# Expert feed-forward loop: transposes of gathered rows run three tiles ahead, with four XIT slots and four PSUM slices for psXI

A Trainium2 kernel in raw Bass, reviewed for correctness before it was run.

## The reference

~~~python
import numpy as np
import jax
import jax.numpy as jnp
def _softmax(x, axis=-1):
    return jax.nn.softmax(x, axis=axis)
def _gelu(x):
    return jax.nn.gelu(x, approximate=True)
def _silu(x):
    return jax.nn.silu(x)
def _sigmoid(x):
    return jax.nn.sigmoid(x)
def _layernorm(x, axis=-1, eps=1e-05):
    m = jnp.mean(x, axis=axis, keepdims=True)
    v = jnp.var(x, axis=axis, keepdims=True)
    return (x - m) / jnp.sqrt(v + eps)
def _scatter_add(tgt, idx, src, axis=0):
    return tgt.at[idx].add(src)
def _segment_sum(src, seg, n):
    return jax.ops.segment_sum(src, seg, n)
kernel_name = 'mk_hybrid_d1_jaxref_r8_fb163c'
def setup_inputs(seed: int=0):
    np.random.seed(seed)
    _w = jnp.asarray
    def _L0_attn_a_setup():
        import math
        import jax, jax.numpy as jnp
        import numpy as np
        B, S, D, H = (2, 256, 128, 16)
        HD = D // H
        key = jax.random.key(seed)
        k1, k2, k3 = jax.random.split(key, 3)
        h = jax.random.normal(k1, (B, S, D), dtype=jnp.float32)
        Wqvk = jax.random.normal(k2, (D, 3 * D), dtype=jnp.float32) * (1.0 / math.sqrt(D))
        Wo = jax.random.normal(k3, (D, D), dtype=jnp.float32) * (1.0 / math.sqrt(D))
        return {'h': h, 'Wqvk': Wqvk, 'Wo': Wo}
    _L0_attn_a_in = _L0_attn_a_setup()
    def _L0_attn_b_setup():
        import jax, jax.numpy as jnp
        import numpy as np
        D_MODEL = 128
        N_HEADS = 16
        D_LATENT = 32
        HEAD_DIM = D_MODEL // N_HEADS
        def apply_rope(x):
            B, T, H, D = x.shape
            inv_freq = 1.0 / 10000.0 ** (jnp.arange(0, D, 2, dtype=jnp.float32) / D)
            t = jnp.arange(T, dtype=jnp.float32)
            freqs = t[:, None] * inv_freq[None, :]
            sin_f = jnp.sin(freqs)[None, :, None, :]
            cos_f = jnp.cos(freqs)[None, :, None, :]
            x1, x2 = jnp.split(x, 2, axis=-1)
            return jnp.concatenate([x1 * cos_f - x2 * sin_f, x1 * sin_f + x2 * cos_f], axis=-1)
        key = jax.random.key(seed)
        ks = jax.random.split(key, 10)
        B, T = (4, 512)
        s = lambda fan_in: 1.0 / np.sqrt(fan_in)
        return {'x': jax.random.normal(ks[0], (B, T, D_MODEL), dtype=jnp.float32), 'Wq': jax.random.normal(ks[1], (D_MODEL, D_MODEL), dtype=jnp.float32) * s(D_MODEL), 'bq': jnp.zeros((D_MODEL,), jnp.float32), 'Wdown': jax.random.normal(ks[2], (D_MODEL, D_LATENT), dtype=jnp.float32) * s(D_MODEL), 'bdown': jnp.zeros((D_LATENT,), jnp.float32), 'Wup': jax.random.normal(ks[3], (D_LATENT, 2 * D_MODEL), dtype=jnp.float32) * s(D_LATENT), 'bup': jnp.zeros((2 * D_MODEL,), jnp.float32), 'Wout': jax.random.normal(ks[4], (D_MODEL, D_MODEL), dtype=jnp.float32) * s(D_MODEL), 'bout': jnp.zeros((D_MODEL,), jnp.float32)}
    _L0_attn_b_in = _L0_attn_b_setup()
    def _L0_ffn_setup():
        import jax, jax.numpy as jnp
        import numpy as np
        from jax import lax
        D_MODEL = 128
        D_FF = 512
        NUM_EXPERTS = 24
        TOP_K = 2
        key = jax.random.key(seed)
        ks = jax.random.split(key, 7)
        s1 = 1.0 / np.sqrt(D_MODEL)
        s2 = 1.0 / np.sqrt(D_FF)
        x = jax.random.normal(ks[0], (2, 128, D_MODEL), dtype=jnp.float32)
        gate_w = jax.random.uniform(ks[1], (D_MODEL, NUM_EXPERTS), jnp.float32, -s1, s1)
        gate_b = jax.random.uniform(ks[2], (NUM_EXPERTS,), jnp.float32, -s1, s1)
        w1 = jax.random.uniform(ks[3], (NUM_EXPERTS, D_MODEL, D_FF), jnp.float32, -s1, s1)
        b1 = jax.random.uniform(ks[4], (NUM_EXPERTS, D_FF), jnp.float32, -s1, s1)
        w2 = jax.random.uniform(ks[5], (NUM_EXPERTS, D_FF, D_MODEL), jnp.float32, -s2, s2)
        b2 = jax.random.uniform(ks[6], (NUM_EXPERTS, D_MODEL), jnp.float32, -s2, s2)
        return {'x': x, 'gate_w': gate_w, 'gate_b': gate_b, 'w1': w1, 'b1': b1, 'w2': w2, 'b2': b2}
    _L0_ffn_in = _L0_ffn_setup()
    _d = {'L0_attn_a_h': _L0_attn_a_in['h'], 'L0_attn_a_Wqvk': _L0_attn_a_in['Wqvk'], 'L0_attn_a_Wo': _L0_attn_a_in['Wo'], 'L0_attn_b_Wq': _L0_attn_b_in['Wq'], 'L0_attn_b_bq': _L0_attn_b_in['bq'], 'L0_attn_b_Wdown': _L0_attn_b_in['Wdown'], 'L0_attn_b_bdown': _L0_attn_b_in['bdown'], 'L0_attn_b_Wup': _L0_attn_b_in['Wup'], 'L0_attn_b_bup': _L0_attn_b_in['bup'], 'L0_attn_b_Wout': _L0_attn_b_in['Wout'], 'L0_attn_b_bout': _L0_attn_b_in['bout'], 'L0_ffn_gate_w': _L0_ffn_in['gate_w'], 'L0_ffn_gate_b': _L0_ffn_in['gate_b'], 'L0_ffn_w1': _L0_ffn_in['w1'], 'L0_ffn_b1': _L0_ffn_in['b1'], 'L0_ffn_w2': _L0_ffn_in['w2'], 'L0_ffn_b2': _L0_ffn_in['b2']}
    _x0 = _d['L0_attn_a_h']
    _d['L0_attn_a_h'] = jax.random.normal(jax.random.fold_in(jax.random.key(seed), 1), (8, 512, 128), dtype=_x0.dtype)
    del _x0
    return _d
def reference(L0_attn_a_h, L0_attn_a_Wqvk, L0_attn_a_Wo, L0_attn_b_Wq, L0_attn_b_bq, L0_attn_b_Wdown, L0_attn_b_bdown, L0_attn_b_Wup, L0_attn_b_bup, L0_attn_b_Wout, L0_attn_b_bout, L0_ffn_gate_w, L0_ffn_gate_b, L0_ffn_w1, L0_ffn_b1, L0_ffn_w2, L0_ffn_b2):
    def _L0_attn_a_ref(h, Wqvk, Wo):
        import math
        import jax, jax.numpy as jnp
        import numpy as np
        B, S, D, H = (2, 256, 128, 16)
        HD = D // H
        b, s, d = h.shape
        qvk = (h @ Wqvk).reshape(b, s, 3, H, HD)
        q, v, k = (qvk[:, :, 0], qvk[:, :, 1], qvk[:, :, 2])
        scores = jnp.einsum('bshi,bthi->bsth', q, k)
        mask = jnp.where(jnp.arange(s)[None, :] > jnp.arange(s)[:, None], jnp.float32(-jnp.inf), jnp.float32(0.0))
        scores = scores + mask[None, :, :, None]
        scores = scores / math.sqrt(d)
        weights = jax.nn.softmax(scores, axis=2)
        wv = jnp.einsum('bsth,bthi->bshi', weights, v).reshape(b, s, d)
        return wv @ Wo
    def _L0_attn_b_ref(x, Wq, bq, Wdown, bdown, Wup, bup, Wout, bout):
        import jax, jax.numpy as jnp
        import numpy as np
        D_MODEL = 128
        N_HEADS = 16
        D_LATENT = 32
        HEAD_DIM = D_MODEL // N_HEADS
        def apply_rope(x):
            B, T, H, D = x.shape
            inv_freq = 1.0 / 10000.0 ** (jnp.arange(0, D, 2, dtype=jnp.float32) / D)
            t = jnp.arange(T, dtype=jnp.float32)
            freqs = t[:, None] * inv_freq[None, :]
            sin_f = jnp.sin(freqs)[None, :, None, :]
            cos_f = jnp.cos(freqs)[None, :, None, :]
            x1, x2 = jnp.split(x, 2, axis=-1)
            return jnp.concatenate([x1 * cos_f - x2 * sin_f, x1 * sin_f + x2 * cos_f], axis=-1)
        B, T, D = x.shape
        H, Dh = (N_HEADS, HEAD_DIM)
        q = x @ Wq + bq
        kv_latent = x @ Wdown + bdown
        kv = kv_latent @ Wup + bup
        q = q.reshape(B, T, H, Dh)
        kv = kv.reshape(B, T, H, 2 * Dh)
        k, v = jnp.split(kv, 2, axis=-1)
        q = apply_rope(q)
        k = apply_rope(k)
        att = jnp.einsum('bthd,btgd->bthg', q, k) / jnp.sqrt(jnp.float32(Dh))
        att = jax.nn.softmax(att, axis=-1)
        out = jnp.einsum('bthg,btgd->bthd', att, v)
        out = out.reshape(B, T, D)
        return out @ Wout + bout
    def _L0_ffn_ref(x, gate_w, gate_b, w1, b1, w2, b2):
        import jax, jax.numpy as jnp
        import numpy as np
        from jax import lax
        D_MODEL = 128
        D_FF = 512
        NUM_EXPERTS = 24
        TOP_K = 2
        gate_scores = jnp.einsum('bsd,de->bse', x, gate_w) + gate_b
        topk_val, topk_idx = lax.top_k(gate_scores, TOP_K)
        sparse_gates = jax.nn.softmax(topk_val, axis=-1)
        combine = jnp.sum(jax.nn.one_hot(topk_idx, NUM_EXPERTS, dtype=x.dtype) * sparse_gates[..., None], axis=-2)
        h = jax.nn.gelu(jnp.einsum('bsd,edf->besf', x, w1) + b1[None, :, None, :], approximate=False)
        y = jnp.einsum('besf,efd->besd', h, w2) + b2[None, :, None, :]
        out = jnp.einsum('bse,besd->bsd', combine, y)
        return out + x
    x = L0_attn_a_h
    x = x + _L0_attn_a_ref(_layernorm(x, axis=-1), L0_attn_a_Wqvk, L0_attn_a_Wo)
    x = x + _L0_ffn_ref(_layernorm(x, axis=-1), L0_ffn_gate_w, L0_ffn_gate_b, L0_ffn_w1, L0_ffn_b1, L0_ffn_w2, L0_ffn_b2)
    x = x + _L0_attn_b_ref(_layernorm(x, axis=-1), L0_attn_b_Wq, L0_attn_b_bq, L0_attn_b_Wdown, L0_attn_b_bdown, L0_attn_b_Wup, L0_attn_b_bup, L0_attn_b_Wout, L0_attn_b_bout)
    x = x + _L0_ffn_ref(_layernorm(x, axis=-1), L0_ffn_gate_w, L0_ffn_gate_b, L0_ffn_w1, L0_ffn_b1, L0_ffn_w2, L0_ffn_b2)
    return x
_drawn_inputs = setup_inputs
def setup_inputs(seed=0):
    import zlib
    import numpy as np
    out = dict(_drawn_inputs(seed))
    spreads = {'L0_attn_b_bq': (0.0, 0.47),
     'L0_attn_b_bdown': (0.0, 0.423),
     'L0_attn_b_bup': (0.0, 0.306),
     'L0_attn_b_bout': (0.0, 0.1)}
    factors = {'L0_ffn_b1': 5.13, 'L0_ffn_b2': 3.699}
    for name, (base, spread) in spreads.items():
        noise = np.random.default_rng([zlib.crc32(name.encode()), seed]).standard_normal(out[name].shape)
        drawn = base * np.exp(spread * noise) if base else spread * noise
        out[name] = jnp.asarray(drawn.astype(out[name].dtype))
    for name, factor in factors.items():
        out[name] = (out[name] * factor).astype(out[name].dtype)
    return out
~~~

## The kernel before

This version passed the check below.

Parts that the change does not touch are left out, as marked.

~~~python
import math
from contextlib import ExitStack
import concourse.bass as bass
from concourse import mybir
F32 = mybir.dt.float32
BF16 = mybir.dt.bfloat16
I32 = mybir.dt.int32
ALU = mybir.AluOpType
ACT = mybir.ActivationFunctionType
AX = mybir.AxisListType
P = 128
D = 128
BATCH, SEQ = 8, 512
TILES = BATCH * SEQ // P
TPB = SEQ // P
H, HD = 16, 8
QUADS = H // 4
UNITS = BATCH * QUADS
STEPS = 10
LAG = 15
AHEAD = 6
SPLIT_AHEAD = 2
PT_SLOTS = 2 * STEPS
QS_RING, KT_RING, V_RING = 4, 4, 12
RING = 2 * TPB
EPS = 1e-5
NEG = -1e30
SLOTS = 6
HEADW = 64
HALF = 64
K48 = SLOTS * HD
LATENT = 32
NE, FF = 24, 512
FC = FF // P
GT = 4
TOKENS = TILES * P
REGION = TOKENS + P
DUMMY = NE * REGION
ROW_W = D + 2
STEP = 8
READ_AT = 4
WEIGHTS_AHEAD = 3
SPIN_TURNED, SPIN_QUERIES, SPIN_EXPS = 2, 2, 18
ROW_TILES = STEP * -(-((2 * TOKENS - NE) // P + NE) // STEP)
GROUPS = TILES // GT
CELLS = GROUPS * NE
HEAD = CELLS - NE - 1
def last_tile_of(g):
    return (2 * (g + 1) * GT * P + NE * (P - 1)) // P - 1
def fetch_at(g):
    return last_tile_of(g) + STEP
def combine_at(g):
    return last_tile_of(g) + 6
def send_at(g):
    return fetch_at(g) + 9
W2_EXPERTS = 6
NOWHERE = 2 * 2 * TOKENS
def hybrid_layer(nc, h, Wqvk, Wo, gate_w, gate_b, w1, w2pack, b1, b2, Wq, bq, Wdown, bdown, Wup, bup, Wout, bout, out):
    ctx = ExitStack()
    with ctx:
        def sb(name, shape, dt=F32):
            return ctx.enter_context(nc.sbuf_tensor(name, shape, dt))
        def ps(name, shape, dt=F32):
            return ctx.enter_context(nc.psum_tensor(name, shape, dt))
        def sem(name):
            return ctx.enter_context(nc.semaphore(name))
        X = sb("X", [P, TILES, D])
        NHALF = sb("NHALF", [P, GT])
        ONE = sb("ONE", [P, 1])
        IDF = sb("IDF", [P, P])
        IDB = sb("IDB", [P, P], BF16)
        LA = sb("LA", [P, 2, P], BF16)
        RA = sb("RA", [P, HALF], BF16)
        LB = sb("LB", [P, 2, P], BF16)
        RB = sb("RB", [P, HALF], BF16)
        WQ = sb("WQ", [D, 3 * D])
        WO = sb("WO", [D, D])
        XN = sb("XN", [P, D])
        ZB = sb("ZB", [P, SEQ], BF16)
        XT = sb("XT", [D, P])
        QK = sb("QK", [P, 2, 2, QUADS, TPB, 4 * HD])
        R1 = sb("R1", [P, 2, D])
        QS = sb("QS", [P, QS_RING, 4 * TPB, HEADW], BF16)
        KS = sb("KS", [P, 2, 4 * TPB, HEADW], BF16)
        QT = sb("QT", [P, 2, 2, TPB, P], BF16)
        QT2 = sb("QT2", [P, 2, 2, TPB, P], BF16)
        KT = sb("KT", [P, KT_RING, 2, TPB, P], BF16)
        V = sb("V", [P, V_RING, H, HD + 1])
        PX = sb("PX", [P, 2, 4, 4])
        NMP = sb("NMP", [P, 2, 2, TPB, 4])
        NM, NMH = NMP[:, :, 0], NMP[:, :, 1]
        PT = sb("PT", [P, PT_SLOTS, SEQ])
        OS = sb("OS", [P, 2, SEQ])
        RS = sb("RS", [P, 4 * TPB])
        WV = sb("WV", [P, TPB, D])
        WVT = sb("WVT", [D, TPB, P])
        XG = sb("XG", [P, 2, GT, 2, ROW_W])
        XGT = sb("XGT", [D, GT, P])
        spent_qk = QK[:, :, :, :, :, :].rearrange("p b i q t c -> p (b i q t c)")
        spent_o = OS[:, :, :].rearrange("p a t -> p (a t)")
        spent_wv = WV[:, :, :].rearrange("p t c -> p (t c)")
        XS = spent_wv[:, 0:2 * D].rearrange("p (a d) -> p a d", a=2)
        XST = spent_wv[:, 2 * D:4 * D].rearrange("p (a t) -> p a t", a=2)
        GW = sb("GW", [D, NE])
        GB = sb("GB", [P, NE])
        ONER = sb("ONER", [1, P])
        UT = sb("UT", [P, P], BF16)
        ONESB = sb("ONESB", [P, P], BF16)
        STAT = sb("STAT", [P, GT, 6])
        MEAN = sb("MEAN", [P, RING, 2])
        RSD = sb("RSD", [P, RING])
        SHIFT = sb("SHIFT", [P, RING])
        STG = sb("STG", [P, GT, 6])
        MEG = sb("MEG", [P, GT, 2])
        RSG = sb("RSG", [P, GT])
        SHG = sb("SHG", [P, GT])
        RSG1 = sb("RSG1", [P, GT])
        IOTA_E = sb("IOTA_E", [P, NE])
        IOTA_J = sb("IOTA_J", [ROW_TILES, 1])
        DEST = sb("DEST", [P, TILES, 2], I32)
        FIRST = sb("FIRST", [P, GT, NE])
        RANKS = sb("RANKS", [P, GT, NE])
        MSK = sb("MSK", [P, GT, NE], BF16)
        TOP = sb("TOP", [P, 2, GT])
        TDIF = sb("TDIF", [P, GT])
        EXPD = sb("EXPD", [P, GT])
        EXP1 = sb("EXP1", [P, GT])
        RUNS = sb("RUNS", [P, GROUPS + 1, NE])
        POS = sb("POS", [P, 2, GT, 2], I32)
        spent_kt = KT[0:ROW_TILES, :, :, :, :].rearrange("p r g t c -> p (r g t c)").bitcast(F32)
        def scratch(at, n):
            return spent_kt[:, at:at + n]
        TK = scratch(0, CELLS + NE)
        TI = spent_kt.bitcast(I32)[:, CELLS + NE:2 * (CELLS + NE)]
        TN, TEND = scratch(2 * (CELLS + NE), CELLS), scratch(3 * CELLS + 2 * NE, CELLS)
        TV, TDV = scratch(4 * CELLS + 2 * NE, CELLS + 1), scratch(5 * CELLS + 3 * NE, CELLS)
        TSUM = scratch(6 * CELLS + 3 * NE, 2 * CELLS)
        DE = sb("DE", [P, CELLS])
        ERB = sb("ERB", [ROW_TILES, 2])
        ERF = sb("ERF", [ROW_TILES, 2])
        EJ = sb("EJ", [1, ROW_TILES], I32)
        RJ = sb("RJ", [1, ROW_TILES], I32)
        B1 = sb("B1", [P, NE * FC])
        W2 = sb("W2", [P, NE, FC * D])
        B2R = sb("B2R", [P, NE * D])
        YB = sb("YB", [P, 2, D])
        XI = sb("XI", [P, STEP, ROW_W])
        XI_I, XG_I = (x.bitcast(I32) for x in (XI[:, :, :], XG[:, :, :, :, :]))
        XIT = sb("XIT", [D, 2, P])
        weights = PT[:, :, :].rearrange("p s t -> p (s t)")
        in_keys = weights[:, 0:STEP * FF]
        W1 = in_keys.rearrange("p (a n) -> p a n", a=STEP)
        HT = QT[:, :, :, :, :].rearrange("p a g s t -> p (a g s t)").bitcast(F32).rearrange("p (a c t) -> p a c t", a=2, c=FC)
        WARM = sb("WARM", [P, 1])
        SETTLE = sb("SETTLE", [P, 1])
        Y = sb("Y", [P, 4, D])
        ahead_of_last = weights[:, 8 * FF:16 * FF].rearrange("p (a k t d) -> p a k t d", a=4, k=2, t=GT)
        of_last = weights[:, 4 * FF:6 * FF].rearrange("p (k t d) -> p k t d", k=2, t=GT)
        def arrived(g):
            return of_last if g == GROUPS - 1 else ahead_of_last[:, g % 4]
        f_w_in = sem("f_w_in")
        f_const = sem("f_const")
        f_empty = [sem(f"f_empty{i}") for i in range(GROUPS // 2)]
        f_refill = sem("f_refill")
        f_stat = sem("f_stat")
        f_var = sem("f_var")
        f_pow = sem("f_pow")
        f_rstd = sem("f_rstd")
        r_stat = sem("r_stat")
        r_var = sem("r_var")
        r_g1 = sem("r_g1")
        r_g2 = sem("r_g2")
        r_pow = sem("r_pow")
        r_rstd = sem("r_rstd")
        r_more = sem("r_more")
        f_eps = sem("f_eps")
        r_eps = sem("r_eps")
        bf_pow = sem("bf_pow")
        br_pow = sem("br_pow")
        r_xg = sem("r_xg")
        r_xg2 = sem("r_xg2")
        r_xadd = sem("r_xadd")
        r_xT = sem("r_xT")
        r_xTc = sem("r_xTc")
        r_lg = sem("r_lg")
        r_link = sem("r_link")
        r_mask = sem("r_mask")
        r_top = sem("r_top")
        r_exp = sem("r_exp")
        r_number = sem("r_number")
        r_rank = sem("r_rank")
        r_pos = sem("r_pos")
        r_gate = sem("r_gate")
        r_scat = [sem(f"r_scat{i}") for i in range(2)]
        e_link = sem("e_link")
        e_flat = sem("e_flat")
        e_turned = sem("e_turned")
        w2_in = sem("w2_in")
        b2_in = sem("b2_in")
        f_biased = sem("f_biased")
        e_settled = sem("e_settled")
        e_tables = sem("e_tables")
        f_load = [sem(f"f_load{i}") for i in range(STEP)]
        f_xiT = sem("f_xiT")
        f_xit = sem("f_xit")
        f_up = sem("f_up")
        f_gelu = sem("f_gelu")
# ... lines 208 to 213 left out
        rows_in = nc.dram_tensor("rows_in", [(NE + 1) * REGION, ROW_W], F32, kind="Internal").ap()
        rows_out = nc.dram_tensor("rows_out", [2 * TOKENS, D], F32, kind="Internal").ap()
        rows_out_v = rows_out.rearrange("(k t p) d -> p k t d", p=P, k=2)
        R_LINKS = 15
        E_HEAD, E_LINKS = 15, 26
        BQ_W = sb("BQ_W", [D, D])
        BQ_B = sb("BQ_B", [1, D])
        BD_W = sb("BD_W", [D, LATENT])
        BD_B = sb("BD_B", [LATENT, 1])
        BU_W = sb("BU_W", [LATENT + 1, 2 * D])
        BO_W = sb("BO_W", [D, D])
        BO_B = sb("BO_B", [1, D])
        LT = sb("LT", [LATENT + 1, 2, P])
        QKR = in_keys[:, 0:16 * D].rearrange("p (a b h d) -> p a b h d", a=RING, b=2, h=H)
        VB = spent_qk[:, 0:8 * D].rearrange("p (a h d) -> p a h d", a=RING, h=H)
        PROD = weights[:, 8 * FF:16 * FF].rearrange("p (a h g d) -> p a h g d", a=2, h=H, g=H)
        ATT = spent_qk[:, 12 * D:16 * D].rearrange("p (a h g) -> p a h g", a=2, h=H)
        AMX = sb("AMX", [P, 2, H])
        spent_qs = QS[:, :, :, :].rearrange("p r t c -> p (r t c)").bitcast(F32)
        PROD2 = [x.rearrange("p (g h d) -> p g h d", g=H, h=H) for x in (weights[:, 16 * FF:20 * FF], spent_qs)]
        ASUM = sb("ASUM", [P, H])
        ARS = sb("ARS", [P, 2, H])
        BWV = spent_o[:, 4 * D:6 * D].rearrange("p (a d) -> p a d", a=2)
        BWVT = spent_o[:, 6 * D:8 * D].rearrange("p (a t) -> p a t", a=2)
        b_w_in = sem("b_w_in")
        b_const = sem("b_const")
        b_xs = sem("b_xs")
        b_xsT = sem("b_xsT")
        b_xst = sem("b_xst")
        b_ql = sem("b_ql")
        b_lat = sem("b_lat")
        b_kv = sem("b_kv")
        b_qk = sem("b_qk")
        b_v = sem("b_v")
        b_prod = sem("b_prod")
        b_att = sem("b_att")
        b_max = sem("b_max")
        b_ex = sem("b_ex")
        b_p2 = sem("b_p2")
        b_red2 = sem("b_red2")
        b_sum = sem("b_sum")
        b_rs = sem("b_rs")
        b_wv = sem("b_wv")
        b_wvT = sem("b_wvT")
        b_wvt = sem("b_wvt")
        b_o = sem("b_o")
        b_x = sem("b_x")
        banks = [ps(f"bank{i}", [P, SEQ]) for i in range(8)]
        psA, psB = banks[0:2], banks[2:4]
        psO, psM = banks[4], banks[5]
        psT = banks[6][:, :].bitcast(BF16).rearrange("p (g s t) -> p g s t", g=2, s=TPB)
        psG = banks[7]
        def choice(at, *shape):
            n = math.prod(shape)
            x = psG[:, at:at + n]
            return x if len(shape) == 1 else x.rearrange("p (a b) -> p a b", a=shape[0])
        LG, CAND = choice(0, GT, NE), choice(9 * NE, GT, NE)
        O1H = [FIRST, choice(13 * NE, GT, NE)]
        TOP2, IDX, POSF = choice(17 * NE, GT), choice(GT * NE, GT), choice(GT * NE, GT, 2)
        psXI, psH, psY = banks[0:2], banks[2:4], banks[4:6]
        psP, psF, psS = banks[0:2], banks[2], banks[4:6]
        EX = [banks[i][:, 0:H * H].rearrange("p (h g) -> p h g", h=H) for i in (3, 6)]
        x_in = [sem(f"x_in{b}") for b in range(BATCH)]
        w_in = sem("w_in")
        const_a = sem("const_a")
        const_ready = sem("const_ready")
        xn_done = sem("xn_done")
        xT_done = sem("xT_done")
        xT_copied = sem("xT_copied")
        qkv_done = sem("qkv_done")
        qk_copied = sem("qk_copied")
        v_copied = sem("v_copied")
        hi_done = sem("hi_done")
        mid_done = sem("mid_done")
        r1_done = sem("r1_done")
        parts_done = sem("parts_done")
        qT_done = sem("qT_done")
        kT_done = sem("kT_done")
        q2T_done = sem("q2T_done")
        qT_copied = sem("qT_copied")
        kT_copied = sem("kT_copied")
        q2T_copied = sem("q2T_copied")
        scoresA_done = sem("scoresA_done")
        max_done = sem("max_done")
        m_hi_done = sem("m_hi_done")
        nm_done = sem("nm_done")
        m_done = sem("m_done")
        scoresB_done = sem("scoresB_done")
        exp_done = sem("exp_done")
        pv_done = sem("pv_done")
        o_copied = sem("o_copied")
        oT_done = sem("oT_done")
        rs_done = sem("rs_done")
        wv_done = sem("wv_done")
        wvT_done = sem("wvT_done")
        wvT_copied = sem("wvT_copied")
        wo_done = sem("wo_done")
        x1_done = sem("x1_done")
        out_sent = sem("out_sent")
        const_v = sem("const_v")
        zeros_in = sem("zeros_in")
        h_v = h.rearrange("b (t p) d -> p (b t) d", p=P)
        out_v = out.rearrange("b (t p) d -> p (b t) d", p=P)
        block = ctx.enter_context(nc.Block())
        def wait(eng, semaphore, n):
            if not isinstance(n, int) or n > 0:
                eng.wait_ge(semaphore, n)
        def exists(T):
            return not isinstance(T, int) or 0 <= T < TILES
        def routed(n):
            return not isinstance(n, int) or 0 <= n < TILES // GT
        STATS_J = {5: 0, 6: 1, 7: 2, 8: 3, 10: 4, 11: 5}
        NORM_J = {13: 0, 14: 1, 17: 2, 18: 3}
        TURN_J, COPY_J, SECOND_J, LOGITS_J, EXP_J, RANKS_J = 20, 21, 22, 23, 35, 36
        TOP_J = {24: 0, 25: 1, 26: 2, 27: 3, 28: 4, 29: 5, 30: 6, 31: 7, 32: 8, 33: 9, 34: 10, 35: 11}
        ROWS_J = {37: 0, 38: 1, 40: 2, 41: 3}
        SENDS = {11: ((0, 0), (0, 1), (1, 0)), 12: ((1, 1), (2, 0)), 13: ((2, 1), (3, 0), (3, 1))}
        LN_J = {2: 0, 4: 1, 5: 2, 6: 3, 8: 4, 10: 5}
# ... lines 332 to 342 left out
        def ffn_consts_pool(pool):
# ... lines 344 to 346 left out
            pool.memset(ONER[:, :], 1.0).then_inc(f_const, 1)
            pool.memset(XI[:, :, :], 0.0).then_inc(f_const, 1)
            pool.iota(IOTA_E[:, :], pattern=[[1, NE]], base=0, channel_multiplier=0,
                      allow_small_or_imprecise_dtypes=True).then_inc(f_const, 1)
# ... lines 351 to 361 left out
        def empty_rows(sp, ph, c):
            places = rows_in.rearrange("(e r) w -> e r w", r=REGION)
            chunk = P * STEP
            for e in range(0, NE, 6):
                sp.dma_start(places[e:e + 6, c * chunk:(c + 1) * chunk, :].rearrange("e (p a) w -> p e (a w)", p=P),
                             XI[:, :, :].rearrange("p a w -> p (a w)").unsqueeze(1).broadcast_to([P, 6, STEP * ROW_W])
                             ).then_inc(f_empty[c], 16)
            if c == GROUPS // 2 - 1:
                sp.dma_start(places[:, TOKENS:REGION, :].rearrange("e p w -> p e w")[:, 0:NE],
                             XI[:, 0:1, :].broadcast_to([P, NE, ROW_W])).then_inc(f_empty[c], 16)
                if ph == 0:
                    sp.dma_start(rows_in[DUMMY:DUMMY + P, :], XI[:, 0, :]).then_inc(f_empty[c], 16)
        def emptied(eng, ph, c):
            last = c == GROUPS // 2 - 1
# ... lines 376 to 459 left out
        def route_transpose(pe, n, par):
            pe.wait_ge(r_xg, n + 1)
            wait(pe, r_pos, n)
            for t in range(GT):
                mm = pe.transpose(psG[:, t * P:(t + 1) * P], XG[:, par, t, 0, 0:D], IDF[:, :])
            mm.then_inc(r_xT, 1)
        def route_copy(act, n):
            act.wait_ge(r_xT, n + 1)
# ... lines 468 to 471 left out
        def route_logits(pe, n):
            pe.wait_ge(r_xTc, n + 1)
            for t in range(GT):
                mm = pe.matmul(psG[:, t * NE:(t + 1) * NE], XGT[:, t, :], GW[:, :], start=True, stop=True)
            mm.then_inc(r_lg, 1)
        def linker(dve, done, base):
            count = [0]
# ... lines 479 to 516 left out
        def route_ranks(pe, n):
# ... lines 518 to 520 left out
            for b in range(GT):
                mm = pe.matmul(ranks[:, b + 1:GT + 1], ONESB[:, :], MSK[:, b:b + 1, :].broadcast_to([P, GT - b, NE]),
                               start=False, stop=(b == GT - 1), skip_group_check=True)
            mm.then_inc(r_rank, 1)
        def route_rows(dve, n, par, i):
            wait(dve, r_link, R_LINKS * n + 12 + min(i, 3))
# ... lines 527 to 656 left out
        def experts_sp(sp, ph):
            base = ph * ROW_TILES
            sp.wait_ge(e_tables, ph + 1)
            def load_weights(j, u):
                e = tile_number(j, 0)
                sp.dma_start(W1[:, u, :], w1[bass.ds(e, 1), :, :].rearrange("a p n -> (a p) n")).then_inc(f_load[u], 16)
            def load_rows(j, u):
                r = tile_number(j, 1)
                sp.dma_start(XI[:, u, :], rows_in[bass.ds(r, P), :]).then_inc(f_load[u], 16)
            def load(j, u):
                if j == 0:
# ... lines 668 to 694 left out
            if ph == 0:
                fetch(sp, ph, GROUPS - 1, 1)
                sp.wait_ge(f_refill, 2)
                for c in range(GROUPS // 2):
                    empty_rows(sp, 1, c)
            if ph == 1:
                for g in range(GROUPS - 1):
                    if send_at(g) >= ROW_TILES:
                        send_tiles(g * GT, (g + 1) * GT)
                send_tiles(TILES - GT, TILES - 2)
                send_tiles(TILES - 2, TILES)
        def experts_pool(pool, ph):
            base = ph * ROW_TILES
            def body(j, u):
                pool.wait_ge(f_y, base + j + 1)
                wait(pool, e_settled, base + j)
                pool.tensor_tensor(SETTLE[:, 0:1], ONE[:, :], ONE[:, :], ALU.mult).then_inc(e_settled, 1)
                pool.indirect_dma_start(out=rows_out, out_offset=bass.IndirectOffsetOnAxis(ap=XI_I[:, u, D + 1:D + 2], axis=0),
                                        in_=Y[:, u % 4, :], in_offset=None, bounds_check=2 * TOKENS - 1,
                                        oob_is_err=False).then_inc(f_ys[u], 16)
                for g in range(2):
                    if ph == 0 and j == combine_at(g) + 10:
                        group_power(pool, GROUPS + g, g)
            over_rows(body)
            if ph == 0:
                for i in range(STEP):
                    pool.wait_ge(f_ys[i], 16 * (ROW_TILES // STEP))
                pool.memset(XI[:, :, :], 0.0).then_inc(f_refill, 1)
                pool.wait_ge(f_refill, 1)
                pool.iota(XI_I[:, :, D + 1], pattern=[[0, STEP]], base=NOWHERE, channel_multiplier=0).then_inc(f_refill, 1)
        def experts_act(act, ph):
            base = ph * ROW_TILES
            act.activation(WARM[:, :], ONE[:, :], ACT.Gelu)
            act.wait_ge(e_tables, ph + 1)
            act.wait_ge(w2_in, 16 * (NE // W2_EXPERTS + 1))
            def gelu(j, u):
                e = tile_number(j)
                act.wait_ge(f_up, base + j + 1)
                for c in range(FC):
                    a = act.activation(HT[:, u % 2, c, :], psH[u % 2][:, c * P:(c + 1) * P], ACT.Gelu,
                                       bias=B1[:, bass.ds(e * FC + c, 1)])
                a.then_inc(f_gelu, 1)
            over_rows(gelu, read_ahead(act, f"act_expert{ph}", (EJ, NE - 1)))
            if ph == 1:
                for i in range(STEP):
                    act.wait_ge(f_ys[i], 16 * (ROW_TILES // STEP) * (ph + 1))
                fetch(act, ph, GROUPS - 1, 1)
        def experts_pe(pe, ph):
            base = ph * ROW_TILES
            def turn(j, u):
                pe.wait_ge(f_load[u], per_buffer(ph, j, 2))
                pe.transpose(psXI[u % 2][:, 0:P], XI[:, u, 0:D], IDF[:, :]).then_inc(f_xiT, 1)
            def up(j, u):
                pe.wait_ge(f_xit, base + j + 1)
                for c in range(FC):
                    mm = pe.matmul(psH[u % 2][:, c * P:(c + 1) * P], W1[:, u, c * P:(c + 1) * P], XIT[:, u % 2, :],
                                   start=True, stop=True)
                mm.then_inc(f_up, 1)
            def down(j, u):
                e = tile_number(j)
                if j + 1 >= ROW_TILES:
                    pe.wait_ge(f_y, base + j - 1)
                pe.wait_ge(f_gelu, base + j + 1)
                for c in range(FC):
                    mm = pe.matmul(psY[u % 2][:, 0:D], HT[:, u % 2, c, :],
                                   W2[:, bass.ds(e, 1), c * D:(c + 1) * D].rearrange("p a d -> p (a d)"),
                                   start=(c == 0), stop=(c == FC - 1))
                mm.then_inc(f_down, 1)
            def body(j, u):
                if j + 1 < ROW_TILES:
                    up(j + 1, (u + 1) % STEP)
                if j + 2 < ROW_TILES:
                    turn(j + 2, (u + 2) % STEP)
                down(j, u)
            pe.wait_ge(e_flat, ph + 1)
            for i in range(2):
                mm = pe.matmul(psG[0:1, i * P:i * P + ROW_TILES], ERF[:, i:i + 1], IDF[0:ROW_TILES, 0:ROW_TILES],
                               start=True, stop=True)
            mm.then_inc(e_turned, 1)
            pe.wait_ge(e_tables, ph + 1)
            pe.wait_ge(w2_in, 16 * (NE // W2_EXPERTS + 1))
            turn(0, 0)
            turn(1, 1)
            up(0, 0)
            over_rows(body, read_ahead(pe, f"pe_expert{ph}", (EJ, NE - 1)))
        def add_fetched(dve, ph, g, half):
            y = arrived(g)[:, :, 2 * half:2 * half + 2]
            if half == 0:
                dve.wait_ge(f_yc[g], 32 * (ph + 1))
            dve.tensor_tensor(y[:, 0], y[:, 0], y[:, 1], ALU.add).then_inc(f_ysum, 1)
        def add_to_tokens(dve, ph, g, half):
            dve.wait_ge(f_ysum, 2 * (ph * GROUPS + g) + half + 1)
            x = tiles_at(X, GT * g + 2 * half, 2)
            dve.tensor_tensor(x, x, arrived(g)[:, 0, 2 * half:2 * half + 2], ALU.add).then_inc(f_done, 1)
        def combine(dve, ph, g, step):
            (add_fetched, add_to_tokens)[step % 2](dve, ph, g, step // 2)
        def experts_dve(dve, ph):
            base = ph * ROW_TILES
            def xi_copy(j, u):
                dve.wait_ge(f_xiT, base + j + 1)
                dve.tensor_copy(XIT[:, u % 2, :], psXI[u % 2][:, 0:P]).then_inc(f_xit, 1)
            def gated(j, u):
                e = tile_number(j)
                dve.wait_ge(f_down, base + j + 1)
                dve.tensor_tensor(YB[:, u % 2, :], psY[u % 2][:, 0:D], B2R[:, bass.ds(e * D, D)], ALU.add).then_inc(f_biased, 1)
                sent_before(dve, ph, j, 4)
                dve.wait_ge(f_biased, base + j + 1)
                dve.tensor_scalar(Y[:, u % 4, :], YB[:, u % 2, :], XI[:, u, D:D + 1], None, ALU.mult).then_inc(f_y, 1)
            def body(j, u):
                if j + 2 < ROW_TILES:
                    xi_copy(j + 2, (u + 2) % STEP)
                gated(j, u)
                for g in range(GROUPS - 1):
                    step = j - combine_at(g)
                    if g == 0 and step == 0:
                        dve.wait_ge(r_xadd, GROUPS * (ph + 1))
                    if 0 <= step < 4:
                        combine(dve, ph, g, step)
                    if ph == 0 and g < 2:
                        if step == 4:
                            dve.wait_ge(f_done, 2 * (g + 1))
                        for i in ((0,), (1,), (2, 3, 4, 5))[step - 4] if 4 <= step < 7 else ():
                            group_stats(dve, GROUPS + g, GT * g, g, i)
                        if step == 7:
                            add_eps(dve, GROUPS + g, MEAN[:, g * GT:(g + 1) * GT, :], f_var, f_eps)
            dve.wait_ge(b2_in, 16)
            dve.wait_ge(e_tables, ph + 1)
            xi_copy(0, 0)
            xi_copy(1, 1)
            over_rows(body, read_ahead(dve, f"dve_expert{ph}", (EJ, NE - 1)))
            for step in range(4):
                combine(dve, ph, GROUPS - 1, step)
        def over_eights(slot):
            for T in range(-3, TILES + 3 * GT):
                slot(T, T % RING, T // GT)
        def attb_load(sp):
            for dst, src in ((BQ_W[:, :], Wq), (BQ_B[:, :], bq), (BD_W[:, :], Wdown), (BD_B[:, :], bdown),
                             (BU_W[0:LATENT, :], Wup), (BU_W[LATENT:LATENT + 1, :], bup), (BO_W[:, :], Wout),
                             (BO_B[:, :], bout)):
                sp.dma_start(dst, src).then_inc(b_w_in, 16)
        def attb_pool(pool):
            def products(T, s):
                par, heads = s % 2, H // 4
                q, k = (QKR[:, s, i] for i in range(2))
                pool.wait_ge(b_qk, 2 * (T + 1))
                wait(pool, b_att, T - 1)
                for a in range(0, H, heads):
                    pool.tensor_tensor(PROD[:, par, a:a + heads], q[:, a:a + heads].unsqueeze(2).broadcast_to([P, heads, H, HD]),
                                       k.unsqueeze(1).broadcast_to([P, heads, H, HD]), ALU.mult).then_inc(b_prod, 1)
            def slot(T, s, g):
                if exists(T + 1):
                    products(T + 1, (s + 1) % RING)
                if s % GT == 0 and 2 <= g + 1 < GROUPS:
                    group_power(pool, GROUPS + g + 1, (g + 1) % 2)
                if s % GT == 3 and routed(g - 1):
                    route_power(pool, GROUPS + g - 1)
                if s % GT == 0 and routed(g - 2):
                    route_numbers(pool, GROUPS + g - 2, g % 2, GT * (g - 2))
                if s % GT == 1 and routed(g - 3):
                    route_settle(pool, GROUPS + g - 3)
                if s % GT == 1 and routed(g - 3) and g >= GROUPS:
                    rows = [(t, k) for t in range(GT) for k in range(2)]
                    route_send(pool, GROUPS + g - 3, (g - 3) % 2, rows)
                if s % GT > 0 and routed(g - 3) and g < GROUPS:
                    rows = (((0, 0), (0, 1), (1, 0)), ((1, 1), (2, 0), (2, 1)), ((3, 0), (3, 1)))[s % GT - 1]
                    route_send(pool, GROUPS + g - 3, (g - 3) % 2, rows)
            pool.wait_ge(f_done, 2 * (GROUPS - 1))
            over_eights(slot)
        def attb_pe(pe):
            def turn_in(T, s):
                pe.wait_ge(b_xs, T + 1)
                wait(pe, b_v, T - 1)
                pe.transpose(psP[s % 2][:, 0:P], XS[:, s % 2, :], IDF[:, :]).then_inc(b_xsT, 1)
                if T < 4:
                    spin(pe, psF, SPIN_EXPS if T == 3 else SPIN_TURNED)
            def queries(T, s):
                ps_ = psP[s % 2]
                pe.wait_ge(b_xst, T + 1)
                pe.matmul(ps_[:, 0:D], XST[:, s % 2, :], BQ_W[:, :], start=True, stop=False)
                pe.matmul(ps_[:, 0:D], ONER[:, :], BQ_B[:, :], start=False, stop=True)
# ... lines 875 to 880 left out
            def turn_out(T, s):
                pe.wait_ge(b_wv, T + 1)
                wait(pe, b_x, T)
                pe.transpose(psF[:, 0:P], BWV[:, s % 2, :], IDF[:, :]).then_inc(b_wvT, 1)
            def project_out(T, s):
                pe.wait_ge(b_wvt, T + 1)
                pe.matmul(psF[:, 0:D], BWVT[:, s % 2, :], BO_W[:, :], start=True, stop=False)
                pe.matmul(psF[:, 0:D], ONER[:, :], BO_B[:, :], start=False, stop=True).then_inc(b_o, 1)
            def total(T, s, half):
# ... lines 890 to 894 left out
                for v in range(half * H // 2, (half + 1) * H // 2):
                    mm = pe.matmul(psS[s % 2][:, 0:D], IDF[:, :], PROD2[s % 2][:, v, :, :], start=(v == 0), stop=(v == H - 1))
                if half == 1:
                    mm.then_inc(b_sum, 1)
            def slot(T, s, g):
                if s % GT == 0 and routed(g - 3):
# ... lines 901 to 976 left out
        def attb_dve(dve):
            def tile_at(x, T):
                return x[:, bass.ds(T, 1), :].rearrange("p a d -> p (a d)")
            def slot(T, s, g):
                V = (s - 1) % RING
# ... lines 982 to 1086 left out
        def _(pool):
            pool.memset(NHALF[:, :], -0.5).then_inc(const_a, 1)
            pool.memset(ONE[:, :], 1.0).then_inc(const_a, 1)
            pool.memset(IDF[:, :], 0.0).then_inc(const_a, 1)
            pool.memset(IDB[:, :], 0.0).then_inc(const_a, 1)
            pool.memset(LA[:, :, :], 0.0).then_inc(const_a, 1)
# ... lines 1093 to 1095 left out
            pool.wait_ge(const_a, 8)
            for m in (IDF, IDB):
                pool.affine_select(out=m[:, :], in_=m[:, :], compare_op=ALU.not_equal, fill=1.0, base=0,
                                   pattern=[[-1, P]], channel_multiplier=1).then_inc(const_ready, 1)
# ... lines 1100 to 1152 left out
        def _(pe):
            def rows_of(j):
                return slice(HEADW * (j % 2), HEADW * (j % 2) + HEADW)
            def x_transpose(T):
# ... lines 1157 to 1160 left out
                wait(pe, v_copied, T)
                pe.transpose(psM[:, 0:P], XN[:, :], IDF[:, :]).then_inc(xT_done, 1)
            def project(T):
                pe.wait_ge(xT_copied, T + 1)
                pe.matmul(psM[:, 0:3 * D], XT[:, :], WQ[:, :], start=True, stop=True).then_inc(qkv_done, 1)
            def transposes(src, done):
                for g in range(2):
                    for t in range(TPB):
                        mm = pe.transpose(psT[:, g, t, :], src[:, 4 * t + 2 * g:4 * t + 2 * g + 2, :], IDB[:, :])
                mm.then_inc(done, 1)
            def q_transposes(u):
                pe.wait_ge(parts_done, 2 * u + 2)
# ... lines 1173 to 1182 left out
            def mask(diagonals, rows, left, right, m, done):
                for half in range(2):
                    mm = pe.matmul(diagonals[:, :, HALF * half:HALF * half + HALF], left[rows, half, :],
                                   right[rows, :].unsqueeze(1).broadcast_to([HALF, m, HALF]), start=False,
                                   stop=(half == 1), skip_group_check=True)
                mm.then_inc(done, 1)
            def scoresA(n, u, k):
                bank = psA[n % 2]
# ... lines 1191 to 1220 left out
            def pv(u, piece):
# ... lines 1222 to 1226 left out
                for t, q0, q1 in (((0, 0, 256),), ((0, 256, 512),), ((1, 128, 512),), ((3, 384, 512), (2, 256, 512)))[piece]:
                    for j in range(4):
# ... lines 1229 to 1234 left out
                        if t == 3:
                            p_ = PT[:, slot0 + 4 + j, 384:512]
                        mm = pe.matmul(psO[32 * j:32 * j + HD + 1, q0:q1], V[:, (T0 + t) % V_RING, 4 * (u % QUADS) + j, :], p_,
                                       start=(piece == 0), stop=(t == 2), skip_group_check=True)
                if piece == 3:
                    mm.then_inc(pv_done, 1)
            def o_transposes(u):
                pe.wait_ge(o_copied, u + 1)
# ... lines 1243 to 1245 left out
                for t in range(TPB):
                    mm = pe.transpose(psM[:, t * P:(t + 1) * P], OS[:, u % 2, t * P:(t + 1) * P], IDF[:, :])
                mm.then_inc(oT_done, 1)
            def wv_transposes(b):
                pe.wait_ge(wv_done, QUADS * (b + 1))
                for t in range(TPB):
                    mm = pe.transpose(psM[:, t * P:(t + 1) * P], WV[:, t, :], IDF[:, :])
                mm.then_inc(wvT_done, 1)
            def out_project(b):
                pe.wait_ge(wvT_copied, b + 1)
                for t in range(TPB):
                    mm = pe.matmul(psM[:, t * P:(t + 1) * P], WVT[:, t, :], WO[:, :], start=True, stop=True)
                mm.then_inc(wo_done, 1)
            def slot(n, u, k):
                if unit(u):
# ... lines 1261 to 1288 left out
            def first_batch():
                pe.wait_ge(const_ready, 2)
                for T in range(TPB):
                    pe.wait_ge(xn_done, T + 1)
                    pe.transpose(psM[:, T * P:(T + 1) * P], WV[:, T, :], IDF[:, :]).then_inc(xT_done, 1)
                pe.wait_ge(w_in, 32)
                for T in range(TPB):
                    pe.wait_ge(xT_copied, T + 1)
                    pe.matmul(banks[T][:, 0:3 * D], WVT[:, T, :], WQ[:, :], start=True, stop=True).then_inc(qkv_done, 1)
            first_batch()
            pe.wait_ge(f_const, 13)
# ... lines 1300 to 1311 left out
        def _(act):
# ... lines 1313 to 1323 left out
            def first_batch():
# ... lines 1325 to 1333 left out
                for T in range(TPB):
                    qkv_copy(T, banks[T])
            def qT_copy(u):
                act.wait_ge(qT_done, u + 1)
# ... lines 1338 to 1484 left out
_OUTS = [((BATCH, SEQ, D), 'float32')]
def kernel(**inputs):
# ... lines 1487 to 1512 left out
    for name, x in given.items():
        a = _np.ascontiguousarray(x)
        arrays[f"in_{name}_dram"] = a
        args.append(nc.dram_tensor(f"in_{name}_dram", a.shape, _mybir.dt.from_np(a.dtype), kind="ExternalInput").ap())
    for i, (shape, dtype) in enumerate(_OUTS):
        dt = _mybir.dt.from_np(_np.dtype(dtype))
        args.append(nc.dram_tensor(f"out_{i}_dram", shape, dt, kind="ExternalOutput").ap())
# ... lines 1520 to 1523 left out
~~~

## The change

The expert loop now transposes and copies each tile of gathered rows three tiles before its down projection, up from two, so that `up` rarely has to wait for the copy out of PSUM. `XIT` grows to four slots. `psXI` becomes four 128-column slices alternating between banks 0 and 1, so neighbouring tiles stay in different banks. The distance is named `TURN_AHEAD` and is used in the prologues and loop bodies of both the PE and the DVE.

~~~diff
--- before.py
+++ after.py
@@ -39,8 +39,9 @@
 ROW_W = D + 2
 STEP = 8
 READ_AT = 4
 WEIGHTS_AHEAD = 3
+TURN_AHEAD = 3
 SPIN_TURNED, SPIN_QUERIES, SPIN_EXPS = 2, 2, 18
 ROW_TILES = STEP * -(-((2 * TOKENS - NE) // P + NE) // STEP)
 GROUPS = TILES // GT
 CELLS = GROUPS * NE
@@ -145,9 +146,9 @@
         B2R = sb("B2R", [P, NE * D])
         YB = sb("YB", [P, 2, D])
         XI = sb("XI", [P, STEP, ROW_W])
         XI_I, XG_I = (x.bitcast(I32) for x in (XI[:, :, :], XG[:, :, :, :, :]))
-        XIT = sb("XIT", [D, 2, P])
+        XIT = sb("XIT", [D, 4, P])
         weights = PT[:, :, :].rearrange("p s t -> p (s t)")
         in_keys = weights[:, 0:STEP * FF]
         W1 = in_keys.rearrange("p (a n) -> p a n", a=STEP)
         HT = QT[:, :, :, :, :].rearrange("p a g s t -> p (a g s t)").bitcast(F32).rearrange("p (a c t) -> p a c t", a=2, c=FC)
@@ -269,9 +270,10 @@
             return x if len(shape) == 1 else x.rearrange("p (a b) -> p a b", a=shape[0])
         LG, CAND = choice(0, GT, NE), choice(9 * NE, GT, NE)
         O1H = [FIRST, choice(13 * NE, GT, NE)]
         TOP2, IDX, POSF = choice(17 * NE, GT), choice(GT * NE, GT), choice(GT * NE, GT, 2)
-        psXI, psH, psY = banks[0:2], banks[2:4], banks[4:6]
+        psXI = [banks[i % 2][:, i // 2 * P:(i // 2 + 1) * P] for i in range(4)]
+        psH, psY = banks[2:4], banks[4:6]
         psP, psF, psS = banks[0:2], banks[2], banks[4:6]
         EX = [banks[i][:, 0:H * H].rearrange("p (h g) -> p h g", h=H) for i in (3, 6)]
         x_in = [sem(f"x_in{b}") for b in range(BATCH)]
         w_in = sem("w_in")
@@ -742,13 +744,13 @@
         def experts_pe(pe, ph):
             base = ph * ROW_TILES
             def turn(j, u):
                 pe.wait_ge(f_load[u], per_buffer(ph, j, 2))
-                pe.transpose(psXI[u % 2][:, 0:P], XI[:, u, 0:D], IDF[:, :]).then_inc(f_xiT, 1)
+                pe.transpose(psXI[u % 4], XI[:, u, 0:D], IDF[:, :]).then_inc(f_xiT, 1)
             def up(j, u):
                 pe.wait_ge(f_xit, base + j + 1)
                 for c in range(FC):
-                    mm = pe.matmul(psH[u % 2][:, c * P:(c + 1) * P], W1[:, u, c * P:(c + 1) * P], XIT[:, u % 2, :],
+                    mm = pe.matmul(psH[u % 2][:, c * P:(c + 1) * P], W1[:, u, c * P:(c + 1) * P], XIT[:, u % 4, :],
                                    start=True, stop=True)
                 mm.then_inc(f_up, 1)
             def down(j, u):
                 e = tile_number(j)
@@ -762,20 +764,20 @@
                 mm.then_inc(f_down, 1)
             def body(j, u):
                 if j + 1 < ROW_TILES:
                     up(j + 1, (u + 1) % STEP)
-                if j + 2 < ROW_TILES:
-                    turn(j + 2, (u + 2) % STEP)
+                if j + TURN_AHEAD < ROW_TILES:
+                    turn(j + TURN_AHEAD, (u + TURN_AHEAD) % STEP)
                 down(j, u)
             pe.wait_ge(e_flat, ph + 1)
             for i in range(2):
                 mm = pe.matmul(psG[0:1, i * P:i * P + ROW_TILES], ERF[:, i:i + 1], IDF[0:ROW_TILES, 0:ROW_TILES],
                                start=True, stop=True)
             mm.then_inc(e_turned, 1)
             pe.wait_ge(e_tables, ph + 1)
             pe.wait_ge(w2_in, 16 * (NE // W2_EXPERTS + 1))
-            turn(0, 0)
-            turn(1, 1)
+            for i in range(TURN_AHEAD):
+                turn(i, i)
             up(0, 0)
             over_rows(body, read_ahead(pe, f"pe_expert{ph}", (EJ, NE - 1)))
         def add_fetched(dve, ph, g, half):
             y = arrived(g)[:, :, 2 * half:2 * half + 2]
@@ -791,19 +793,19 @@
         def experts_dve(dve, ph):
             base = ph * ROW_TILES
             def xi_copy(j, u):
                 dve.wait_ge(f_xiT, base + j + 1)
-                dve.tensor_copy(XIT[:, u % 2, :], psXI[u % 2][:, 0:P]).then_inc(f_xit, 1)
+                dve.tensor_copy(XIT[:, u % 4, :], psXI[u % 4]).then_inc(f_xit, 1)
             def gated(j, u):
                 e = tile_number(j)
                 dve.wait_ge(f_down, base + j + 1)
                 dve.tensor_tensor(YB[:, u % 2, :], psY[u % 2][:, 0:D], B2R[:, bass.ds(e * D, D)], ALU.add).then_inc(f_biased, 1)
                 sent_before(dve, ph, j, 4)
                 dve.wait_ge(f_biased, base + j + 1)
                 dve.tensor_scalar(Y[:, u % 4, :], YB[:, u % 2, :], XI[:, u, D:D + 1], None, ALU.mult).then_inc(f_y, 1)
             def body(j, u):
-                if j + 2 < ROW_TILES:
-                    xi_copy(j + 2, (u + 2) % STEP)
+                if j + TURN_AHEAD < ROW_TILES:
+                    xi_copy(j + TURN_AHEAD, (u + TURN_AHEAD) % STEP)
                 gated(j, u)
                 for g in range(GROUPS - 1):
                     step = j - combine_at(g)
                     if g == 0 and step == 0:
@@ -818,10 +820,10 @@
                         if step == 7:
                             add_eps(dve, GROUPS + g, MEAN[:, g * GT:(g + 1) * GT, :], f_var, f_eps)
             dve.wait_ge(b2_in, 16)
             dve.wait_ge(e_tables, ph + 1)
-            xi_copy(0, 0)
-            xi_copy(1, 1)
+            for i in range(TURN_AHEAD):
+                xi_copy(i, i)
             over_rows(body, read_ahead(dve, f"dve_expert{ph}", (EJ, NE - 1)))
             for step in range(4):
                 combine(dve, ph, GROUPS - 1, step)
         def over_eights(slot):
~~~

## The check

The check is the build for the chip, then a run in the instruction-level simulator with its race detector on. The run must end, and the outputs must be finite and agree with the reference within bounds. The ways it can end:

A. it passes
B. a data race: two accesses to the same memory (SBUF, PSUM or DRAM) that nothing orders, a PSUM bank conflict among them
C. a semaphore race: a wait that different increments can meet, or an increment or clear that is not ordered with a wait and can change what the wait sees
D. deadlock or hang: instructions wait on each other for ever, whether the build finds the cycle, the simulator stops, or the run times out
E. NaN or inf turns up in an output or on the way
F. wrong values: finite, but they differ from the reference by more than the check allows
G. a read of memory that was never written or still holds another tile's data, or an access out of bounds
H. the build refuses the kernel: no space, an operand or instruction that the hardware rules do not allow, or a check of the builder such as low-precision accumulation
I. the chip stops the program with an error

## The review, before the run

**psY, banks 4 and 5: least trust.** `down(j)` on the PE writes `psY[u % 2][:, 0:D]`. `gated(j)` on the DVE reads it in the `YB` add. `down(j)` therefore overwrites what `gated(j-2)` reads, and something must order the two. `down` waits explicitly for the DVE only under `if j + 1 >= ROW_TILES: pe.wait_ge(f_y, base + j - 1)`. In all other trips the order was borrowed from `up(j+1)`, which waits for `f_xit >= base + j + 2`, that is, for copy j+1.

- Before: DVE trip j issued copy j+2 and then `gated(j)`. Copy j+1 was therefore in trip j-1, after `gated(j-2)`. Waiting for it also covered the psY read.
- After: DVE trip j issues copy j+3 first. Copy j+1 is now in trip j-2, ahead of `gated(j-2)`. The same wait covers only `gated(j-3)`, which is in the other bank.

With j = 2: PE trip 2 runs `up(3)` (needs copy 3), `turn(5)`, `down(2)` into `psY[0]`. Copy 3 is the first instruction of DVE trip 0, and the read of `psY[0]` by `gated(0)` follows it.

Other paths to that order:
- `f_gelu` comes from ACT, which waits only for `f_up`.
- `f_load` for tile j+3 is in a buffer eight deep. Its refill can depend on tile j-5, not on j-2.
- `f_y` is awaited by the PE only in the last trip.

None of them closes it. The write and the read of the same bytes are unordered from j = 2 to j = ROW_TILES-2, in both phases.

**psXI, banks 0 and 1.** In the steady state, `turn(j+3)` goes to bank (j+1)%2 after `up(j+1)` has waited for copy j+1. Only copy j+2 can be pending, and it is in the other bank, so this is safe.

The prologue differs. `for i in range(TURN_AHEAD): turn(i, i)` puts turn 0 and turn 2 both in bank 0. Copy 0 may start once `f_xiT` reaches base+1, and turn 2 waits only for `f_load[2]`. A PE write to columns 128:256 can meet a DVE read of columns 0:128. The Trainium skill's PSUM page says two engines on one bank and quadrant collide even at disjoint columns. This is a second unordered pair.

**XIT.** Copy j+3 reuses the slot that `up(j-1)` read. It waits for turn j+3, which the PE issues after `up(j+1)`. Matmuls finish in order, so this is safe. The index `u % 4` is consistent because STEP = 8.

**psH and HT.** `up(j+1)` follows `down(j-1)`, which waited for gelu j-1. Gelu j waits for `up(j)`, which comes after `down(j-2)`. Both are unchanged and safe.

**Counts.** Prologue 0, 1, 2 plus trips guarded by `j + TURN_AHEAD < ROW_TILES` give 88 turns and 88 copies per phase. `f_xiT` and `f_xit` still advance by ROW_TILES, so `base` holds.

**Deadlock.** Turn j+3 needs a load one tile earlier than before. Eight XI and W1 slots leave room: that refill needs tile j-5 finished. Combine for group g starts six tiles after its last tile and the fetch is at plus eight, so DVE trip last+6 needs load last+9, which depends only on older tiles. No cycle appears.

**Space.** XIT grows by 1 KiB per partition. The declared SBUF tensors add up to about 208,400 bytes before padding, against about 212,800 usable. PSUM still holds eight banks.

**Shapes and numerics.** The slices are [128, 128] fp32. Each transpose overwrites and nothing in the expert loop accumulates in banks 0 and 1. The values would be unchanged if the order held. In practice the DVE read normally comes early, so wrong numbers are less likely than a race report.

Chances: A 8%, B 84%, C 2%, D 2%, E 0.5%, F 1.5%, G 0.5%, H 1%, I 0.5%.

Forecast: B

## The result

The version failed with a data race.

~~~text
PsumBankConflict: PSUM bank conflict (core 0): PE WRITE(bank0) and the earlier DVE READ(bank0) both use PSUM bank 0, partitions 0-31, and nothing orders them: the earlier instruction is DVE instruction #959 and engine PE is only synchronized with DVE instructions through #958. Two engines may not access one 2048-byte PSUM bank within the same 32-partition quadrant at the same time, reads included and whether or not their bytes overlap (here partitions 0-127 on DVE and 0-127 on PE): the bank is one single-ported RAM per partition and the hardware does not arbitrate. On trn2 the NEFF runs to completion and NRT reports TRAINIUM_NC_ERROR_TYPE_PSUM_COLLISION (NRT_EXEC_COMPLETED_WITH_ERR, code 1004), a colliding read can return corrupted data and a colliding Activation or DVE write is mostly dropped; measured for every pairing of a PE write, an Activation read or write and a DVE read or write in one block, clean across quadrants and across banks. Order the two with a semaphore wait, or put them on different banks. (neuron-cc's scheduler fences such pairs, in a pass concourse does not run; Tile serializes the accesses to each PSUM bank.)
Prior Instruction I-28673 : DVE TensorCopy wait:S[f_xiT]>=1 out=[dt.float32@XIT_set:[[512, 128], [1, 128]]] in=[dt.float32@bank0_set:[[512, 128], [1, 128]]]  update:S[f_xit]++1
Current Instruction I-11077 :  PE Matmult wait:S[f_load2]>=32 out=[dt.float32@bank0_set+128:[[512, 128], [1, 128]]] in=[dt.float32@IDF_set:[[128, 128], [1, 128]], dt.float32@XI_set+260:[[1040, 128], [1, 128]]] start_tensor_calc=True stop_tensor_calc=True is_transpose=True tile_size=(128, 128) tile_position=(0, 0)  update:S[f_xiT]++1
~~~

## The repair

A later version passed the same check. Against the failing version:

~~~diff
--- before.py
+++ after.py
@@ -141,19 +141,19 @@
         ERF = sb("ERF", [ROW_TILES, 2])
         EJ = sb("EJ", [1, ROW_TILES], I32)
         RJ = sb("RJ", [1, ROW_TILES], I32)
         B1 = sb("B1", [P, NE * FC])
         W2 = sb("W2", [P, NE, FC * D])
         B2R = sb("B2R", [P, NE * D])
         YB = sb("YB", [P, 2, D])
         XI = sb("XI", [P, STEP, ROW_W])
         XI_I, XG_I = (x.bitcast(I32) for x in (XI[:, :, :], XG[:, :, :, :, :]))
-        XIT = sb("XIT", [D, 4, P])
+        XIT = sb("XIT", [D, 3, P])
         weights = PT[:, :, :].rearrange("p s t -> p (s t)")
         in_keys = weights[:, 0:STEP * FF]
         W1 = in_keys.rearrange("p (a n) -> p a n", a=STEP)
         HT = QT[:, :, :, :, :].rearrange("p a g s t -> p (a g s t)").bitcast(F32).rearrange("p (a c t) -> p a c t", a=2, c=FC)
         WARM = sb("WARM", [P, 1])
         SETTLE = sb("SETTLE", [P, 1])
         Y = sb("Y", [P, 4, D])
         ahead_of_last = weights[:, 8 * FF:16 * FF].rearrange("p (a k t d) -> p a k t d", a=4, k=2, t=GT)
         of_last = weights[:, 4 * FF:6 * FF].rearrange("p (k t d) -> p k t d", k=2, t=GT)
@@ -265,19 +265,19 @@
         psT = banks[6][:, :].bitcast(BF16).rearrange("p (g s t) -> p g s t", g=2, s=TPB)
         psG = banks[7]
         def choice(at, *shape):
             n = math.prod(shape)
             x = psG[:, at:at + n]
             return x if len(shape) == 1 else x.rearrange("p (a b) -> p a b", a=shape[0])
         LG, CAND = choice(0, GT, NE), choice(9 * NE, GT, NE)
         O1H = [FIRST, choice(13 * NE, GT, NE)]
         TOP2, IDX, POSF = choice(17 * NE, GT), choice(GT * NE, GT), choice(GT * NE, GT, 2)
-        psXI = [banks[i % 2][:, i // 2 * P:(i // 2 + 1) * P] for i in range(4)]
+        psXI = [banks[i][:, 0:P] for i in (0, 1, 6)]
         psH, psY = banks[2:4], banks[4:6]
         psP, psF, psS = banks[0:2], banks[2], banks[4:6]
         EX = [banks[i][:, 0:H * H].rearrange("p (h g) -> p h g", h=H) for i in (3, 6)]
         x_in = [sem(f"x_in{b}") for b in range(BATCH)]
         w_in = sem("w_in")
         const_a = sem("const_a")
         const_ready = sem("const_ready")
         xn_done = sem("xn_done")
         xT_done = sem("xT_done")
@@ -739,29 +739,29 @@
             over_rows(gelu, read_ahead(act, f"act_expert{ph}", (EJ, NE - 1)))
             if ph == 1:
                 for i in range(STEP):
                     act.wait_ge(f_ys[i], 16 * (ROW_TILES // STEP) * (ph + 1))
                 fetch(act, ph, GROUPS - 1, 1)
         def experts_pe(pe, ph):
             base = ph * ROW_TILES
             def turn(j, u):
                 pe.wait_ge(f_load[u], per_buffer(ph, j, 2))
-                pe.transpose(psXI[u % 4], XI[:, u, 0:D], IDF[:, :]).then_inc(f_xiT, 1)
+                pe.transpose(psXI[j % 3], XI[:, u, 0:D], IDF[:, :]).then_inc(f_xiT, 1)
             def up(j, u):
                 pe.wait_ge(f_xit, base + j + 1)
                 for c in range(FC):
-                    mm = pe.matmul(psH[u % 2][:, c * P:(c + 1) * P], W1[:, u, c * P:(c + 1) * P], XIT[:, u % 4, :],
+                    mm = pe.matmul(psH[u % 2][:, c * P:(c + 1) * P], W1[:, u, c * P:(c + 1) * P], XIT[:, j % 3, :],
                                    start=True, stop=True)
                 mm.then_inc(f_up, 1)
             def down(j, u):
                 e = tile_number(j)
-                if j + 1 >= ROW_TILES:
-                    pe.wait_ge(f_y, base + j - 1)
+                if base + j >= 2:
+                    pe.wait_ge(f_biased, base + j - 1)
                 pe.wait_ge(f_gelu, base + j + 1)
                 for c in range(FC):
                     mm = pe.matmul(psY[u % 2][:, 0:D], HT[:, u % 2, c, :],
                                    W2[:, bass.ds(e, 1), c * D:(c + 1) * D].rearrange("p a d -> p (a d)"),
                                    start=(c == 0), stop=(c == FC - 1))
                 mm.then_inc(f_down, 1)
             def body(j, u):
                 if j + 1 < ROW_TILES:
                     up(j + 1, (u + 1) % STEP)
@@ -788,19 +788,19 @@
             dve.wait_ge(f_ysum, 2 * (ph * GROUPS + g) + half + 1)
             x = tiles_at(X, GT * g + 2 * half, 2)
             dve.tensor_tensor(x, x, arrived(g)[:, 0, 2 * half:2 * half + 2], ALU.add).then_inc(f_done, 1)
         def combine(dve, ph, g, step):
             (add_fetched, add_to_tokens)[step % 2](dve, ph, g, step // 2)
         def experts_dve(dve, ph):
             base = ph * ROW_TILES
             def xi_copy(j, u):
                 dve.wait_ge(f_xiT, base + j + 1)
-                dve.tensor_copy(XIT[:, u % 4, :], psXI[u % 4]).then_inc(f_xit, 1)
+                dve.tensor_copy(XIT[:, j % 3, :], psXI[j % 3]).then_inc(f_xit, 1)
             def gated(j, u):
                 e = tile_number(j)
                 dve.wait_ge(f_down, base + j + 1)
                 dve.tensor_tensor(YB[:, u % 2, :], psY[u % 2][:, 0:D], B2R[:, bass.ds(e * D, D)], ALU.add).then_inc(f_biased, 1)
                 sent_before(dve, ph, j, 4)
                 dve.wait_ge(f_biased, base + j + 1)
                 dve.tensor_scalar(Y[:, u % 4, :], YB[:, u % 2, :], XI[:, u, D:D + 1], None, ALU.mult).then_inc(f_y, 1)
             def body(j, u):
                 if j + TURN_AHEAD < ROW_TILES:
~~~

## Which parts matter

Each of these was run through the same check:

- the repair without its part at lines 150 to 150 (from `XIT = sb("XIT", [D, 4, P])`) of the failing version: passed the check
- only the part of the repair at lines 150 to 150 (from `XIT = sb("XIT", [D, 4, P])`) of the failing version: was refused by the build ("IndexError: index 3 for dimension 1 is out of range [0, 3) for [128, 3, 128]. Note bass does not support negative indexing. /   line 781, in experts_pe: over_rows(body, read_ahead(pe, f"pe_expert{ph}", (EJ, NE - 1))) /   line 648, in over_rows: body(j, j % STEP)")
- only the part of the repair at lines 274 to 274 (from `psXI = [banks[i % 2][:, i // 2 * P:(i // 2 + 1) * P] for i in range(4)`) of the failing version: was refused by the build ("IndexError: list index out of range /   line 781, in experts_pe: over_rows(body, read_ahead(pe, f"pe_expert{ph}", (EJ, NE - 1))) /   line 648, in over_rows: body(j, j % STEP)")
- the repair without its part at lines 748 to 748 (from `pe.transpose(psXI[u % 4], XI[:, u, 0:D], IDF[:, :]).then_inc(f_xiT, 1)`) of the failing version: was refused by the build ("IndexError: list index out of range /   line 781, in experts_pe: over_rows(body, read_ahead(pe, f"pe_expert{ph}", (EJ, NE - 1))) /   line 648, in over_rows: body(j, j % STEP)")
- the repair without its part at lines 752 to 752 (from `mm = pe.matmul(psH[u % 2][:, c * P:(c + 1) * P], W1[:, u, c * P:(c + 1`) of the failing version: was refused by the build ("IndexError: index 3 for dimension 1 is out of range [0, 3) for [128, 3, 128]. Note bass does not support negative indexing. /   line 781, in experts_pe: over_rows(body, read_ahead(pe, f"pe_expert{ph}", (EJ, NE - 1))) /   line 648, in over_rows: body(j, j % STEP)")
- the repair without its part at lines 797 to 797 (from `dve.tensor_copy(XIT[:, u % 4, :], psXI[u % 4]).then_inc(f_xit, 1)`) of the failing version: was refused by the build ("IndexError: index 3 for dimension 1 is out of range [0, 3) for [128, 3, 128]. Note bass does not support negative indexing. /   line 826, in experts_dve: over_rows(body, read_ahead(dve, f"dve_expert{ph}", (EJ, NE - 1))) /   line 648, in over_rows: body(j, j % STEP)")

## Why

**The reported pair.** The tool's two instructions can be placed by their waits.

- The DVE TensorCopy waits `S[f_xiT]>=1`. In `xi_copy` the wait is `base + j + 1`, so base is 0 and j is 0. This is `xi_copy(0, 0)`, which reads `psXI[0]`, bank 0 columns 0:128.
- The PE transpose waits `S[f_load2]>=32` and writes `bank0_set+128`. Buffer 2 is u = 2, and `psXI[2]` is `banks[2 % 2]`, columns 128:256. This is `turn(2, 2)`, also in bank 0.

Both are in the prologues: `for i in range(TURN_AHEAD): turn(i, i)` on the PE and `xi_copy(i, i)` on the DVE.

**Why nothing orders them.** Copy 0 may start as soon as turn 0 has raised `f_xiT` to 1. Turn 2 waits only for its load. The PE's first wait on `f_xit` is in `up(0, 0)`, which comes after all three turns. The tool says the same: the copy is DVE #959, and the PE is synchronized only through #958.

Before the change the prologue held only turns 0 and 1, in banks 0 and 1. Turn 2 was in trip 0, after `up(0, 0)` had waited for copy 0. Looking one tile further ahead moved turn 2 in front of that wait. The four slices have disjoint columns but lie in only two banks, and PSUM conflicts are counted per bank and quadrant.

In the steady state two banks are enough. `turn(j+3)` uses bank (j+1)%2 and follows `up(j+1)`, which waited for copy j+1.

**The repair.** `psXI = [banks[i][:, 0:P] for i in (0, 1, 6)]` gives each of the three prologue turns its own bank. In trip j, `turn(j+3)` reuses `psXI[j % 3]`, after `up(j+1)` has waited for copy j+1 and hence copy j. By the code that cures the reported pair: the three prologue turns no longer share a bank, and an existing semaphore orders every later reuse by the turns of a phase. The repair passed as a whole; no run that got past the build has this part without the `down` part.

The repair indexes by `j % 3`. STEP is 8 and not a multiple of 3, so `u % 3` would give slot 0 to both u = 6 and u = 0, two tiles apart instead of three. By the steady-state argument above, a reuse two tiles apart would still be ordered here; that form is not run.

The single-part runs show that the indices must stay within the sizes. Without the part in `turn`, `up` or `xi_copy`, the build stops with an IndexError. Those refusals say nothing about the race. Shrinking `XIT` to three slots plays no part in the cure: the repair without it passed.

**The second change in the repair.** `down` now waits `f_biased >= base + j - 1` in every trip from `base + j >= 2`, where the failing version waited on `f_y` only in the last. `gated(j-2)` raises `f_biased` to exactly that value once its add has read `psY`.

In the failing version, `up(j+1)` waits for copy j+1. That copy now sits in DVE trip j-2, ahead of `gated(j-2)`. By the visible code, `down(j)` may therefore overwrite `psY` bytes still being read, from j = 2 to j = 86 (ROW_TILES is 88). Before the change the copy sat in trip j-1, and the same wait covered the read.

**Not settled.** The check stopped at the prologue conflict, and no run shows the repair without the `down` part. Whether the checker would also have reported `psY` is not run, and some code that issues the loads and reads the tables is left out. A smaller cure for the reported pair alone would keep four slices and issue `up(0, 0)` before `turn(2, 2)`. It is not run, and it would leave `psY` as it was.

## On a chip

Yes, if the two overlap in time: by the Trainium skill's page "PSUM — Partial Sum Buffer", a PE write and a DVE read in one bank and quadrant raise PSUM_COLLISION (status 1004) even at disjoint columns, and the copy into `XIT` can receive wrong data. The `psY` overwrite, if unordered as the visible code suggests, could also give wrong sums. How often either pair would overlap on a chip is not shown.

## The review in hindsight

The review forecast B, and its second finding is exactly the reported pair. The deciding step was treating the prologue apart from the loop: "turn 0 and turn 2 both in bank 0. Copy 0 may start once `f_xiT` reaches base+1, and turn 2 waits only for `f_load[2]`." It then counted the conflict by bank, not by column. It also cleared the steady state correctly, since `up(j+1)` has waited for copy j+1.

It gave the least trust to `psY`, which is not what the tool reported. The prologue runs before trip 2, so its conflict comes first. The repair's new wait on `f_biased` is consistent with the `psY` argument, but no run isolates it. "The write and the read of the same bytes are unordered" is therefore firmer than the evidence, because it rests partly on how loads are issued, which the review itself states only as "can depend on".

## What to carry to other kernels

When a software pipeline looks one step further ahead, replay its prologue separately: work moved there can pass in front of the wait that used to order it. Count PSUM buffers that two engines share by bank and quadrant, since between two engines column slices of one bank are not separate buffers. Also list each buffer whose reuse is ordered only by a wait meant for another buffer, and recompute what that wait covers at the new distance. When the number of buffers does not divide the ring's step, an index taken from the ring slot shortens the reuse distance at the wrap: index by the trip, or check the order again at that shorter distance.
